# A change to a kernel

A Trainium2 kernel in Tile for eight cores. Each change is traced through the code before it is run; then its result is given, and at the end why.

## The inputs

From the reference program:

~~~python
kernel_name = 'mk_xattn_seq_d2_seqx_r4_8bc5f0'
~~~

The reference program's inputs, by name, type and shape, before any split over the cores:

~~~text
x: bfloat16 [16, 112, 256]
ctx_768: bfloat16 [16, 375, 192]
L0_xattn_ln1_g: bfloat16 [4, 256]
L0_xattn_ln1_b: bfloat16 [4, 256]
L0_xattn_w_qkv: bfloat16 [4, 256, 3072]
L0_xattn_w_sa_o: bfloat16 [4, 1024, 256]
L0_xattn_b_sa_o: bfloat16 [4, 256]
L0_xattn_ln2_g: bfloat16 [4, 256]
L0_xattn_ln2_b: bfloat16 [4, 256]
L0_xattn_w_q: bfloat16 [4, 256, 1024]
L0_xattn_w_kv: bfloat16 [4, 192, 2048]
L0_xattn_w_ca_o: bfloat16 [4, 1024, 256]
L0_xattn_b_ca_o: bfloat16 [4, 256]
L0_xattn_ln3_g: bfloat16 [4, 256]
L0_xattn_ln3_b: bfloat16 [4, 256]
L0_xattn_w_ff1: bfloat16 [4, 256, 1024]
L0_xattn_b_ff1: bfloat16 [4, 1024]
L0_xattn_w_ff2: bfloat16 [4, 1024, 256]
L0_xattn_b_ff2: bfloat16 [4, 256]
L1_xattn_W_proj: bfloat16 [192, 256]
L1_xattn_b_proj: bfloat16 [256]
L1_xattn_g_state: bfloat16 [256]
L1_xattn_beta_state: bfloat16 [256]
L1_xattn_g_input: bfloat16 [256]
L1_xattn_beta_input: bfloat16 [256]
L1_xattn_g_out: bfloat16 [256]
L1_xattn_beta_out: bfloat16 [256]
L1_xattn_W_u: bfloat16 [512, 256]
L1_xattn_b_u: bfloat16 [256]
L1_xattn_W_r: bfloat16 [512, 256]
L1_xattn_b_r: bfloat16 [256]
L1_xattn_W_n: bfloat16 [512, 256]
L1_xattn_b_n: bfloat16 [256]
~~~

## The kernel

This version passes the check below.

~~~python
import concourse.bass as bass
from concourse import mybir
from concourse.masks import make_identity
F = mybir.dt.float32
B = mybir.dt.bfloat16
AF = mybir.ActivationFunctionType
ALU = mybir.AluOpType
DEPTH, NB, N, S, D, CT, H, DH, MLP = 4, 2, 112, 375, 256, 192, 16, 64, 1024
INNER = H * DH
CH = 125
PADQ = 16
EPS = 1e-5
RLO, RHI = 1e-25, 1e25
def input_shard_spec():
    m = ("core_a", "core_b", "hbm")
    return {"x": (m, None, None), "ctx_768": (m, None, None)}
class Rot:
    def __init__(self, tiles):
        self.t, self.i = tiles, -1
    def next(self):
        self.i += 1
        return self.t[self.i % len(self.t)]
def kernel(tc, ins, outs):
    nc = tc.nc
    out = outs[0]
    L0 = lambda k: ins["L0_xattn_" + k]
    L1 = lambda k: ins["L1_xattn_" + k]
    kp = tc.sbuf_pool(name="keep", bufs=1)
    with kp as kp:
        K = {}
        with tc.sbuf_pool(name="const", bufs=1) as cp, tc.sbuf_pool(name="wp", bufs=1) as wp, \
                tc.sbuf_pool(name="wk", bufs=2) as wk, tc.psum_pool(name="ps", bufs=1) as pp:
            fast(tc, ins, L0, L1, K, kp, cp, wp, wk, pp)
        bad = nc.values_load(K["flag"][0:1, 0:1])
        with tc.If(bad != 0, preferred_fallthrough_block=False):
            with tc.sbuf_pool(name="sw", bufs=1) as wp, tc.sbuf_pool(name="sk", bufs=2) as wk, \
                    tc.psum_pool(name="sps", bufs=2) as pp:
                slow(tc, ins, L0, L1, K, wp, wk, pp)
        res, every = K["res"], K["every"]
        with tc.collective(replica_groups=[list(range(8))], shared_outs=[every[:]], sems=1) as cc:
            (recv,) = cc.sems
            cc.remote_dma_broadcast_einops(every[:], res[:].rearrange("p b d -> p (b d)"), remote_sem=recv, repeat="R p f -> S p R f")
            cc.wait_inc(recv, 16, acquire=[every[:]])
        nc.sync.dma_start(out=out.rearrange("(r b) n d -> n r b d", b=NB), in_=every[:].rearrange("p r (b d) -> p r b d", b=NB))
def fast(tc, ins, L0, L1, K, kp, cp, wp, wk, pp):
        nc = tc.nc
        def s_t():
            return pp.tile([128, 512], F, name="sc", tag="sc", bufs=3)
        def mm_t():
            return pp.tile([128, 512], F, name="ch", tag="ch", bufs=3)
        def f_t():
            return pp.tile([128, 512], F, name="fl", tag="fl", bufs=2)
        def o_t(shape, dt=F):
            return pp.tile(shape, dt, name="ch", tag="ch", bufs=3)
        ident = K["ident"] = kp.tile([128, 128], B, name="ident")
        make_identity(nc, ident[:])
        xr0 = K["xr0"] = kp.tile([N, NB, D], B, name="xr0")
        nc.sync.dma_start(out=xr0[:], in_=ins["x"].rearrange("b n d -> n b d"))
        cx = cp.tile([CH, NB, 3, CT], B, name="cx")
        for b in range(NB):
            nc.sync.dma_start(out=cx[:, b], in_=ins["ctx_768"][b].rearrange("(c p) d -> p c d", p=CH))
        rows = ["ln1_g", "ln1_b", "ln2_g", "ln2_b", "ln3_g", "ln3_b"]
        prow = cp.tile([128, 128], B, name="prow")
        nc.gpsimd.memset(prow[:], 0.0)
        pidx, r = K.setdefault("pidx", {}), 0
        for k in rows:
            nc.scalar.dma_start(out=prow[r:r + 8, :], in_=L0(k).rearrange("l (k p) -> (l k) p", p=128))
            pidx[k] = r
            r += 8
        nc.scalar.dma_start(out=prow[r:r + 32, :], in_=L0("b_ff1").rearrange("l (k p) -> (l k) p", p=128))
        pidx["b_ff1"] = r
        r += 32
        for k in ("b_proj", "g_state", "beta_state", "g_input", "beta_input", "b_r"):
            nc.scalar.dma_start(out=prow[r:r + 2, :], in_=L1(k).rearrange("(k p) -> k p", p=128))
            pidx[k] = r
            r += 2
        par = K["par"] = kp.tile([128, 128], F, name="par")
        def pcol(k, i):
            return par[:, pidx[k] + i:pidx[k] + i + 1]
        KK = {"sa_o": 8, "q": 2, "ca_o": 8, "ff1": 2, "ff2": 8}
        W = {}
        def load_qkv(l):
            W["qkv", l] = w = wp.tile([128, 2, 3 * INNER], B, name="w_qkv", bufs=2)
            src = L0("w_qkv")[l].rearrange("(k p) n -> p k n", p=128)
            for j in range(3):
                nc.sync.dma_start(out=w[:, :, j * INNER:(j + 1) * INNER], in_=src[:, :, j * INNER:(j + 1) * INNER])
        def load_kv(l):
            W["kv", l] = wkv[l % 2]
            src = L0("w_kv")[l]
            nc.sync.dma_start(out=wkv[l % 2][:, 0, :], in_=src[0:128, :])
            nc.sync.dma_start(out=wkv[l % 2][0:64, 1, :], in_=src[128:192, :])
        def load_w(nm, l):
            w = L0("w_" + nm)[l]
            W[nm, l] = wp.tile([128, KK[nm], w.shape[1]], B, name="w_" + nm)
            nc.sync.dma_start(out=W[nm, l][:], in_=w.rearrange("(k p) n -> p k n", p=128))
        used = {}
        def after(nm, l):
            used[nm, l] = used.get((nm, l), 0) + 1
            if used[nm, l] == NB and l + 1 < DEPTH:
                load_w(nm, l + 1)
        wkv = [cp.tile([128, 2, 2 * INNER], B, name=f"wkv{i}") for i in range(2)]
        for t in wkv:
            nc.vector.memset(t[64:128, 1, :], 0.0)
        load_qkv(0)
        load_kv(0)
        for nm in KK:
            load_w(nm, 0)
        load_qkv(1)
        load_kv(1)
        bias3 = K["bias3"] = {}
        for k in ("b_sa_o", "b_ca_o", "b_ff2"):
            bias3[k] = kp.tile([N, DEPTH * D], B, name="bc_" + k)
            nc.scalar.dma_start(out=bias3[k][:], in_=L0(k).rearrange("l d -> (l d)").partition_broadcast(N))
        bias1 = K["bias1"] = {}
        for k in ("g_out", "beta_out", "b_u", "b_n", "b_proj"):
            bias1[k] = kp.tile([128, D], B, name="bc1_" + k)
            nc.scalar.dma_start(out=bias1[k][:], in_=L1(k)[:].partition_broadcast(128))
        mhalf = K["mhalf"] = kp.tile([128, 1], F, name="mhalf")
        nc.gpsimd.memset(mhalf[:], -0.5)
        tp = o_t([128, 128], B)
        nc.tensor.transpose(tp[:], prow[:], ident[:])
        nc.vector.tensor_copy(par[:], tp[:])
        xs = []
        for b in range(NB):
            x = wk.tile([N, D], F, name=f"x{b}", tag=f"x{b}", bufs=2)
            nc.vector.tensor_copy(x[:], xr0[:, b])
            xs.append(x)
        ctxT = K["ctxT"] = kp.tile([128, 2, 768], B, name="ctxT")
        nc.gpsimd.memset(ctxT[:], 0.0)
        for b in range(NB):
            for c in range(3):
                t0 = b * S + c * CH
                tp = o_t([128, 256], B)
                nc.tensor.transpose(tp[:, 0:CH], cx[:, b, c, 0:128], ident[0:CH, 0:CH])
                nc.tensor.transpose(tp[0:64, 128:128 + CH], cx[:, b, c, 128:192], ident[0:CH, 0:CH])
                nc.vector.tensor_copy(ctxT[:, 0, t0:t0 + CH], tp[:, 0:CH])
                nc.scalar.copy(ctxT[0:64, 1, t0:t0 + CH], tp[0:64, 128:128 + CH])
        def rot(n, shape, name, dt=B, pad=None, ones=None):
            ts = []
            for i in range(n):
                t = cp.tile(shape, dt, name=f"{name}{i}")
                if pad is not None:
                    nc.gpsimd.memset(t[(slice(None),) + pad], 0.0)
                if ones is not None:
                    nc.gpsimd.memset(t[(slice(None),) + ones], 1.0)
                ts.append(t)
            return Rot(ts)
        hTs = [rot(3, [128, 2 * N + PADQ], f"hT{b}", pad=(slice(2 * N, None),)) for b in range(NB)]
        aTs = [rot(2, [128, 8 * N + PADQ], f"aT{b}", pad=(slice(8 * N, None),)) for b in range(NB)]
        qbs = [rot(2, [128, 16 * N], f"qb{b}", pad=(slice(None),)) for b in range(NB)]
        ks_ = [rot(1, [128, 8 * N + PADQ], f"ks{b}", pad=(slice(8 * N, None),)) for b in range(NB)]
        vss = [rot(1, [N, H, DH + 1], f"vs{b}", ones=(slice(None), slice(DH, None))) for b in range(NB)]
        e1s = [rot(3, [N, 4 * N + PADQ], f"e1{b}", pad=(slice(4 * N, None),)) for b in range(NB)]
        e2s = [rot(3, [CH, 12 * N + PADQ], f"e2{b}", pad=(slice(12 * N, None),)) for b in range(NB)]
        kTs = [cp.tile([128, 8, 384], B, name=f"kT{b}") for b in range(NB)]
        vcs = [cp.tile([CH, 3, H, DH + 1], B, name=f"vc{b}") for b in range(NB)]
        for b in range(NB):
            nc.gpsimd.memset(kTs[b][:, :, S:384], 0.0)
            nc.gpsimd.memset(vcs[b][:, :, :, DH:DH + 1], 1.0)
        def ln_stats(x):
            st = wk.tile([N, 6], F, name="st", bufs=4)
            mv = wk.tile([N, 2], F, name="mv", bufs=4)
            rs = wk.tile([N, 1], F, name="rs", bufs=4)
            nc.vector.bn_stats(st[:], x)
            nc.vector.bn_aggr(mv[:], st[:])
            nc.vector.tensor_scalar_add(mv[:, 1:2], mv[:, 1:2], EPS)
            nc.gpsimd.tensor_tensor(rs[:], mv[:, 1:2], mhalf[0:N], op=ALU.pow)
            return mv, rs
        def ln_T(b, x, g, bt, l):
            mv, rs = ln_stats(x[:])
            xn = wk.tile([N, D], B, name="xn", bufs=4)
            nc.vector.tensor_scalar(xn[:], x[:], mv[:, 0:1], rs[:], op0=ALU.subtract, op1=ALU.mult)
            return t_affine(b, xn, g, bt, l)
        def t_affine(b, xn, g, bt, l):
            hT = hTs[b].next()
            tp = o_t([128, 2, N], B)
            for k in range(2):
                nc.tensor.transpose(tp[:, k], xn[:, k * 128:(k + 1) * 128], ident[0:N, 0:N])
            for k in range(2):
                nc.vector.tensor_scalar(hT[:, k * N:(k + 1) * N], tp[:, k], pcol(g, 2 * l + k), pcol(bt, 2 * l + k),
                                        op0=ALU.mult, op1=ALU.add)
            return hT
        def ev(eng, o, i):
            if eng == "v":
                nc.vector.tensor_copy(o, i)
            else:
                nc.scalar.copy(o, i)
        def proj_T(w, hT, dst, engs, c0=0, bd=False):
            for g in range(2):
                ps = mm_t()
                for j in range(4):
                    m = g * 4 + j
                    for k in range(2):
                        nc.tensor.matmul(ps[:, j * N:(j + 1) * N], w[:, k, c0 + m * 128:c0 + (m + 1) * 128],
                                         hT[:, k * N:(k + 1) * N], start=k == 0, stop=k == 1)
                if bd:
                    d4 = dst[:, g * 8 * N:(g + 1) * 8 * N].rearrange("p (a i n) -> p a i n", i=2, n=N)
                    p3 = ps[:, 0:4 * N].rearrange("p (a n) -> p a n", n=N)
                    ev("v", d4[0:64, :, 0], p3[0:64])
                    ev("a", d4[64:128, :, 1], p3[64:128])
                else:
                    ev(engs[g % len(engs)], dst[:, g * 4 * N:(g + 1) * 4 * N], ps[:, 0:4 * N])
                yield 0.46
        def norm_group(O, attn, j, b, i):
            rc = rall[:, b, i * H + j * 4:i * H + j * 4 + 4]
            nc.vector.reciprocal(rc, O[0:N, :, DH])
            nc.vector.tensor_tensor(attn[:, j * 256:(j + 1) * 256].rearrange("p (h d) -> p h d", d=DH),
                                    O[0:N, :, 0:DH], rc.unsqueeze(2).to_broadcast([N, 4, DH]), op=ALU.mult)
        def attn_T(attn, aT, g, eng):
            tp = o_t([128, 4, N], B)
            for j in range(4):
                c = (g * 4 + j) * 128
                nc.tensor.transpose(tp[:, j], attn[:, c:c + 128], ident[0:N, 0:N])
            ev(eng, aT[:, g * 4 * N:(g + 1) * 4 * N].rearrange("p (a n) -> p a n", n=N), tp[:])
        def self_attn(b, q, kk, vs, aT, i):
            attn = wk.tile([N, INNER], B, name=f"attn{b}", bufs=2)
            for j in range(4):
                ps = s_t()
                e = e1s[b].next()
                for pl in range(2):
                    p = j * 2 + pl
                    nc.tensor.matmul(ps[:, pl * 2 * N:(pl + 1) * 2 * N], kk[:, p * N:p * N + 128],
                                     q[:, p * 2 * N:(p + 1) * 2 * N], start=True, stop=True)
                nc.scalar.activation(e[:, 0:4 * N], ps[0:N, 0:4 * N], AF.Exp, scale=0.125)
                O = o_t([128, 4, DH + 1])
                for hh in range(4):
                    nc.tensor.matmul(O[:, hh], e[:, hh * N:hh * N + 128], vs[:, j * 4 + hh], start=True, stop=True)
                norm_group(O, attn, j, b, i)
                yield 0.37
                if j % 2:
                    attn_T(attn, aT, j // 2, "a")
                    yield 0.23
        def cross_attn(b, q, kT, vc, aT, i):
            attn = wk.tile([N, INNER], B, name=f"attn{b}", bufs=2)
            for j in range(4):
                e = e2s[b].next()
                for u in range(3):
                    ps = s_t()
                    for v in range(2):
                        pl, c = (u * 2 + v) // 3, (u * 2 + v) % 3
                        p = j * 2 + pl
                        nc.tensor.matmul(ps[:, v * 2 * N:(v + 1) * 2 * N], kT[:, p, c * CH:c * CH + 128],
                                         q[:, p * 2 * N:(p + 1) * 2 * N], start=True, stop=True)
                    nc.scalar.activation(e[:, u * 4 * N:(u + 1) * 4 * N], ps[0:CH, 0:4 * N], AF.Exp, scale=0.125)
                    yield 0.23
                O = o_t([128, 4, DH + 1])
                for hh in range(4):
                    for c in range(3):
                        cc = (((hh // 2) * 3 + c) * 2 + hh % 2) * N
                        nc.tensor.matmul(O[:, hh], e[:, cc:cc + 128], vc[:, c, j * 4 + hh], start=c == 0, stop=c == 2)
                norm_group(O, attn, j, b, i)
                yield 0.4
                if j % 2:
                    attn_T(attn, aT, j // 2, "v")
                    yield 0.23
        def out_proj(aT, w, xb, b):
            ps = mm_t()
            for k in range(8):
                nc.tensor.matmul(ps[:, 0:D], aT[:, k * N:k * N + 128], w[:, k], start=k == 0, stop=k == 7)
            x = wk.tile([N, D], F, name=f"x{b}", tag=f"x{b}", bufs=2)
            nc.vector.tensor_tensor(x[:], ps[0:N, 0:D], xb[:], op=ALU.add)
            return x
        def add_bias(x, k, l):
            xb = wk.tile([N, D], F, name="xb", bufs=3)
            nc.gpsimd.tensor_tensor(xb[:], x[:], bias3[k][:, l * D:(l + 1) * D], op=ALU.add)
            return xb
        def kv_proj(l, b, w):
            kT, vc = kTs[b], vcs[b]
            for m in range(8):
                ps = f_t()
                for k in range(2):
                    nc.tensor.matmul(ps[:, 0:S], w[:, k, m * 128:(m + 1) * 128], ctxT[:, k, b * S:(b + 1) * S],
                                     start=k == 0, stop=k == 1)
                ev("a", kT[:, m, 0:S], ps[:, 0:S])
            for c in range(3):
                for hf in range(2):
                    ps = f_t()
                    for k in range(2):
                        t0 = b * S + c * CH
                        nc.tensor.matmul(ps[:], ctxT[:, k, t0:t0 + 128], w[:, k, INNER + hf * 512:INNER + (hf + 1) * 512],
                                         start=k == 0, stop=k == 1)
                    ev("v", vc[:, c, hf * 8:(hf + 1) * 8, 0:DH], ps[0:CH].rearrange("p (h d) -> p h d", d=DH))
        W1 = {}
        def load_w1():
            for k in ("W_proj", "W_u", "W_r", "W_n"):
                kk = 2 if k == "W_proj" else 4
                W1[k] = cp.tile([128, kk, D], B, name="w1_" + k)
                if k == "W_proj":
                    nc.gpsimd.memset(W1[k][:], 0.0)
                    nc.sync.dma_start(out=W1[k][:, 0], in_=L1(k)[0:128])
                    nc.sync.dma_start(out=W1[k][0:64, 1], in_=L1(k)[128:192])
                else:
                    nc.sync.dma_start(out=W1[k][:], in_=L1(k).rearrange("(k p) n -> p k n", p=128))
        def chain(b):
            x = xs[b]
            for l in range(DEPTH):
                if b == 0:
                    if 0 < l < DEPTH - 1:
                        load_qkv(l + 1)
                    if l == DEPTH - 1:
                        load_w1()
                w = W["qkv", l]
                hT = ln_T(b, x, "ln1_g", "ln1_b", l)
                xb = add_bias(x, "b_sa_o", l)
                yield 0.11
                q, kb, vs = qbs[b].next(), ks_[b].next(), vss[b].next()
                yield from proj_T(w, hT, q, "", bd=True)
                yield from proj_T(w, hT, kb, "av", c0=INNER)
                for hf in range(2):
                    ps = mm_t()
                    for k in range(2):
                        nc.tensor.matmul(ps[:], hT[:, k * N:k * N + 128], w[:, k, 2 * INNER + hf * 512:2 * INNER + (hf + 1) * 512],
                                         start=k == 0, stop=k == 1)
                    ev("v", vs[:, hf * 8:(hf + 1) * 8, 0:DH], ps[0:N].rearrange("p (h d) -> p h d", d=DH))
                    yield 0.53
                aT = aTs[b].next()
                yield from self_attn(b, q, kb, vs, aT, 2 * l)
                x = out_proj(aT, W["sa_o", l], xb, b)
                after("sa_o", l)
                yield 1.05
                kv_proj(l, b, W["kv", l])
                if b == NB - 1 and l + 2 < DEPTH:
                    load_kv(l + 2)
                hT = ln_T(b, x, "ln2_g", "ln2_b", l)
                xb = add_bias(x, "b_ca_o", l)
                yield 0.11
                q = qbs[b].next()
                yield from proj_T(W["q", l], hT, q, "", bd=True)
                after("q", l)
                aT = aTs[b].next()
                yield from cross_attn(b, q, kTs[b], vcs[b], aT, 2 * l + 1)
                x = out_proj(aT, W["ca_o", l], xb, b)
                after("ca_o", l)
                yield 1.05
                hT = ln_T(b, x, "ln3_g", "ln3_b", l)
                xb = add_bias(x, "b_ff2", l)
                yield 0.11
                gT = aTs[b].next()
                for g in range(2):
                    ps = mm_t()
                    for j in range(4):
                        m = g * 4 + j
                        for k in range(2):
                            nc.tensor.matmul(ps[:, j * N:(j + 1) * N], W["ff1", l][:, k, m * 128:(m + 1) * 128],
                                             hT[:, k * N:(k + 1) * N], start=k == 0, stop=k == 1)
                    for j in range(4):
                        m = g * 4 + j
                        nc.scalar.activation(gT[:, m * N:(m + 1) * N], ps[:, j * N:(j + 1) * N], AF.Gelu,
                                             bias=pcol("b_ff1", l * 8 + m))
                after("ff1", l)
                yield 0.94
                x = out_proj(gT, W["ff2", l], xb, b)
                after("ff2", l)
                yield 1.05
            yield from final(b, x)
        res = K["res"] = kp.tile([N, NB, D], B, name="res")
        K["every"] = kp.tile([N, 8, NB * D], B, name="every")
        NR = DEPTH * 2 * H + 1
        rall = cp.tile([N, NB, NR], F, name="rall")
        ones = cp.tile([N, 1], B, name="ones")
        nc.vector.memset(ones[:], 1.0)
        tok = [cp.tile([CH, 3, D + 1], B, name=f"tok{b}") for b in range(NB)]
        tokT = [cp.tile([128, 2, 384], B, name=f"tokT{b}") for b in range(NB)]
        def final(b, x):
            nc.gpsimd.memset(tokT[b][:, :, S:384], 0.0)
            nc.gpsimd.memset(tok[b][:, :, D:D + 1], 1.0)
            for m in range(2):
                ps = f_t()
                for k in range(2):
                    nc.tensor.matmul(ps[:, 0:S], W1["W_proj"][:, k, m * 128:(m + 1) * 128], ctxT[:, k, b * S:(b + 1) * S],
                                     start=k == 0, stop=k == 1)
                nc.vector.tensor_scalar_add(tokT[b][:, m, 0:S], ps[:, 0:S], pcol("b_proj", m))
            for c in range(3):
                ps = f_t()
                t0 = b * S + c * CH
                for k in range(2):
                    nc.tensor.matmul(ps[:, 0:D], ctxT[:, k, t0:t0 + 128], W1["W_proj"][:, k, :], start=k == 0, stop=k == 1)
                nc.vector.tensor_tensor(tok[b][:, c, 0:D], ps[0:CH, 0:D], bias1["b_proj"][0:CH], op=ALU.add)
            xh = wk.tile([N, D], B, name="xh")
            nc.vector.tensor_copy(xh[:], x[:])
            tp = o_t([128, 2, N], B)
            for k in range(2):
                nc.tensor.transpose(tp[:, k], xh[:, k * 128:(k + 1) * 128], ident[0:N, 0:N])
            xT = wk.tile([128, 2, N], B, name="xT")
            nc.vector.tensor_copy(xT[:], tp[:])
            psT = ln_T(b, x, "g_state", "beta_state", 0)
            ps = mm_t()
            for c in range(3):
                for k in range(2):
                    nc.tensor.matmul(ps[:, c * N:(c + 1) * N], tokT[b][:, k, c * CH:c * CH + 128], xT[:, k],
                                     start=k == 0, stop=k == 1)
            e = e2s[b].next()
            nc.scalar.activation(e[:, 0:3 * N], ps[0:CH, 0:3 * N], AF.Exp, scale=1.0 / 16.0)
            O = o_t([128, D + 1])
            for c in range(3):
                nc.tensor.matmul(O[:], e[:, c * N:c * N + 128], tok[b][:, c], start=c == 0, stop=c == 2)
            rc = rall[:, b, NR - 1:NR]
            nc.vector.reciprocal(rc, O[0:N, D:D + 1])
            rt = wk.tile([N, D], F, name="rt")
            nc.vector.tensor_scalar_mul(rt[:], O[0:N, 0:D], rc)
            inT = ln_T(b, rt, "g_input", "beta_input", 0)
            cat = [psT[:, 0:128], psT[:, N:N + 128], inT[:, 0:128], inT[:, N:N + 128]]
            pr = mm_t()
            for m in range(2):
                for k in range(4):
                    nc.tensor.matmul(pr[:, m * N:(m + 1) * N], W1["W_r"][:, k, m * 128:(m + 1) * 128], cat[k][:, 0:N],
                                     start=k == 0, stop=k == 3)
            pu = mm_t()
            for k in range(4):
                nc.tensor.matmul(pu[:, 0:D], cat[k], W1["W_u"][:, k], start=k == 0, stop=k == 3)
            rr = wk.tile([128, 2 * N], F, name="rr")
            hb = wk.tile([128, 2], F, name="hb")
            nc.vector.tensor_scalar_mul(hb[:], par[:, pidx["b_r"]:pidx["b_r"] + 2], 0.5)
            for m in range(2):
                nc.scalar.activation(rr[:, m * N:(m + 1) * N], pr[:, m * N:(m + 1) * N], AF.Tanh, bias=hb[:, m:m + 1], scale=0.5)
            nc.vector.tensor_scalar(rr[:], rr[:], 0.5, 0.5, op0=ALU.mult, op1=ALU.add)
            rp = hTs[b].next()
            nc.vector.tensor_tensor(rp[:, 0:2 * N], rr[:], psT[:, 0:2 * N], op=ALU.mult)
            cat2 = [rp[:, 0:128], rp[:, N:N + 128], cat[2], cat[3]]
            pn = mm_t()
            for k in range(4):
                nc.tensor.matmul(pn[:, 0:D], cat2[k], W1["W_n"][:, k], start=k == 0, stop=k == 3)
            zu = wk.tile([N, D], F, name="zu")
            nc.vector.tensor_tensor(zu[:], pu[0:N, 0:D], bias1["b_u"][0:N], op=ALU.add)
            nc.scalar.activation(zu[:], zu[:], AF.Tanh, scale=0.5)
            zn = wk.tile([N, D], F, name="zn")
            nc.vector.tensor_tensor(zn[:], pn[0:N, 0:D], bias1["b_n"][0:N], op=ALU.add)
            nc.scalar.activation(zn[:], zn[:], AF.Tanh)
            nc.vector.tensor_tensor(zn[:], zn[:], x[:], op=ALU.subtract)
            nc.vector.scalar_tensor_tensor(zn[:], zu[:], 1.0, zn[:], op0=ALU.add, op1=ALU.mult)
            nc.vector.scalar_tensor_tensor(zn[:], zn[:], 0.5, x[:], op0=ALU.mult, op1=ALU.add)
            mv, rs = ln_stats(zn[:])
            nc.vector.tensor_scalar(zn[:], zn[:], mv[:, 0:1], rs[:], op0=ALU.subtract, op1=ALU.mult)
            nc.vector.tensor_tensor(zn[:], zn[:], bias1["g_out"][0:N], op=ALU.mult)
            nc.vector.tensor_tensor(res[:, b], zn[:], bias1["beta_out"][0:N], op=ALU.add)
            yield 1.0
        gens = [chain(b) for b in range(NB)]
        vt = [0.0, 7.0]
        live = [0, 1]
        while live:
            b = min(live, key=lambda i: vt[i])
            try:
                vt[b] += next(gens[b])
            except StopIteration:
                live.remove(b)
        ok = wk.tile([N, NB * NR], F, name="ok")
        rf = rall[:].rearrange("p b r -> p (b r)")
        nc.vector.scalar_tensor_tensor(ok[:], rf, RLO, rf, op0=ALU.max, op1=ALU.is_equal)
        nc.vector.scalar_tensor_tensor(ok[:], rf, RHI, ok[:], op0=ALU.is_le, op1=ALU.mult)
        okr = wk.tile([N, 1], B, name="okr")
        nc.vector.tensor_reduce(okr[:], ok[:], axis=mybir.AxisListType.X, op=ALU.min)
        pf = o_t([128, 8])
        nc.tensor.matmul(pf[0:1, 0:1], okr[:], ones[:], start=True, stop=True)
        flag = K["flag"] = kp.tile([1, 1], mybir.dt.int32, name="flag")
        nc.vector.tensor_scalar(flag[:], pf[0:1, 0:1], N - 0.5, None, op0=ALU.is_lt)
def slow(tc, ins, L0, L1, K, wp, wk, pp):
    nc = tc.nc
    ident, par, pidx, ctxT, bias3, bias1 = (K[k] for k in ("ident", "par", "pidx", "ctxT", "bias3", "bias1"))
    AX = mybir.AxisListType.X
    def ps():
        return pp.tile([128, 512], F, name="pm", tag="pm")
    def transp(dst, src, n, m):
        t = pp.tile([128, 128], B, name="pt", tag="pt")
        nc.tensor.transpose(t[0:m, 0:n], src, ident[0:n, 0:n])
        nc.vector.tensor_copy(dst, t[0:m, 0:n])
    def load(w, kk, name):
        t = wp.tile([128, kk, w.shape[1]], B, name=name)
        if w.shape[0] % 128:
            nc.vector.memset(t[64:128, kk - 1, :], 0.0)
            for k in range(kk):
                r = min(128, w.shape[0] - k * 128)
                nc.sync.dma_start(out=t[0:r, k], in_=w[k * 128:k * 128 + r])
        else:
            nc.sync.dma_start(out=t[:], in_=w.rearrange("(k p) n -> p k n", p=128))
        return t
    def ln(x, dst):
        st = wk.tile([N, 6], F, name="st")
        mv = wk.tile([N, 2], F, name="mv")
        rs = wk.tile([N, 1], F, name="rs")
        nc.vector.bn_stats(st[:], x)
        nc.vector.bn_aggr(mv[:], st[:])
        nc.vector.tensor_scalar_add(mv[:, 1:2], mv[:, 1:2], EPS)
        nc.gpsimd.tensor_tensor(rs[:], mv[:, 1:2], K["mhalf"][0:N], op=ALU.pow)
        nc.vector.tensor_scalar(dst, x, mv[:, 0:1], rs[:], op0=ALU.subtract, op1=ALU.mult)
    def ln_T(x, g, bt, l, name):
        xn = wk.tile([N, D], B, name="xn")
        ln(x, xn[:])
        hT = wk.tile([128, 2, N], B, name=name)
        for k in range(2):
            transp(hT[:, k], xn[:, k * 128:(k + 1) * 128], N, 128)
            c, d = pidx[g] + 2 * l + k, pidx[bt] + 2 * l + k
            nc.vector.tensor_scalar(hT[:, k], hT[:, k], par[:, c:c + 1], par[:, d:d + 1], op0=ALU.mult, op1=ALU.add)
        return hT
    def mm(dst, lhs, rhs, kk):
        for k in range(kk):
            nc.tensor.matmul(dst, lhs(k), rhs(k), start=k == 0, stop=k == kk - 1)
    def soft(s, nk, scale, vfun, dst, nd):
        mx = wk.tile([N, 1], F, name="mx")
        sm = wk.tile([N, 1], F, name="sm")
        e = wk.tile([N, 384], B, name="e")
        nc.vector.tensor_reduce(mx[:], s, axis=AX, op=ALU.max)
        nc.vector.tensor_scalar_mul(mx[:], mx[:], -scale)
        nc.scalar.activation(e[:, 0:nk], s, AF.Exp, bias=mx[:], scale=scale, accum_out=sm[:])
        nc.vector.reciprocal(sm[:], sm[:])
        ch = CH if nk == S else nk
        eT = wk.tile([128, 3, N], B, name="eT")
        O = ps()
        for c in range(nk // ch):
            transp(eT[0:ch, c], e[:, c * ch:(c + 1) * ch], N, ch)
        mm(O[0:N, 0:nd], lambda c: eT[0:ch, c], vfun, nk // ch)
        nc.vector.tensor_scalar_mul(dst, O[0:N, 0:nd], sm[:])
    def attn_out(qT, kT, nk, v, w, x, bias):
        a = wk.tile([N, INNER], B, name="a")
        for h in range(H):
            o, p = (h % 2) * 64, h // 2
            s = ps()
            nc.tensor.matmul(s[0:N, 0:nk], qT[o:o + 64, p], kT[o:o + 64, p, 0:nk], start=True, stop=True)
            soft(s[0:N, 0:nk], nk, 0.125, lambda c: v[:, c, h * DH:(h + 1) * DH], a[:, h * DH:(h + 1) * DH], DH)
        aT = wk.tile([128, 8, N], B, name="aT")
        for k in range(8):
            transp(aT[:, k], a[:, k * 128:(k + 1) * 128], N, 128)
        return resid(aT, w, x, bias)
    def resid(aT, w, x, bias):
        o = ps()
        mm(o[0:N, 0:D], lambda k: aT[:, k], lambda k: w[:, k], 8)
        y = wk.tile([N, D], F, name="x", bufs=3)
        nc.vector.tensor_tensor(y[:], o[0:N, 0:D], x[:], op=ALU.add)
        nc.vector.tensor_tensor(y[:], y[:], bias, op=ALU.add)
        return y
    def proj_T(w, hT, c0, name):
        t = wk.tile([128, 8, N], B, name=name)
        for m in range(8):
            o = ps()
            mm(o[:, 0:N], lambda k: w[:, k, c0 + m * 128:c0 + (m + 1) * 128], lambda k: hT[:, k], 2)
            nc.vector.tensor_copy(t[:, m], o[:, 0:N])
        return t
    xs = []
    for b in range(NB):
        x = wk.tile([N, D], F, name="x", bufs=3)
        nc.vector.tensor_copy(x[:], K["xr0"][:, b])
        xs.append(x)
    for l in range(DEPTH):
        bl = lambda k: bias3[k][:, l * D:(l + 1) * D]
        wqkv = load(L0("w_qkv")[l], 2, "wqkv")
        wkv = load(L0("w_kv")[l], 2, "wkv")
        wl = {k: load(L0("w_" + k)[l], kk, "w" + k) for k, kk in (("sa_o", 8), ("q", 2), ("ca_o", 8), ("ff1", 2), ("ff2", 8))}
        for b in range(NB):
            x, t0 = xs[b], b * S
            hT = ln_T(x[:], "ln1_g", "ln1_b", l, "hT")
            qT = proj_T(wqkv, hT, 0, "qT")
            kT = proj_T(wqkv, hT, INNER, "kT")
            v = wk.tile([N, 1, INNER], B, name="v")
            for hf in range(2):
                o = ps()
                c0 = 2 * INNER + hf * 512
                mm(o[0:N], lambda k: hT[:, k], lambda k: wqkv[:, k, c0:c0 + 512], 2)
                nc.vector.tensor_copy(v[:, 0, hf * 512:(hf + 1) * 512], o[0:N])
            x = attn_out(qT, kT, N, v, wl["sa_o"], x, bl("b_sa_o"))
            hT = ln_T(x[:], "ln2_g", "ln2_b", l, "hT")
            qT = proj_T(wl["q"], hT, 0, "qT")
            kc = wk.tile([128, 8, S], B, name="kc", bufs=1)
            vc = wk.tile([CH, 3, INNER], B, name="vc", bufs=1)
            for m in range(8):
                o = ps()
                mm(o[:, 0:S], lambda k: wkv[:, k, m * 128:(m + 1) * 128], lambda k: ctxT[:, k, t0:t0 + S], 2)
                nc.vector.tensor_copy(kc[:, m], o[:, 0:S])
            for c in range(3):
                for hf in range(2):
                    o = ps()
                    c0 = INNER + hf * 512
                    mm(o[0:CH], lambda k: ctxT[:, k, t0 + c * CH:t0 + (c + 1) * CH], lambda k: wkv[:, k, c0:c0 + 512], 2)
                    nc.vector.tensor_copy(vc[:, c, hf * 512:(hf + 1) * 512], o[0:CH])
            x = attn_out(qT, kc, S, vc, wl["ca_o"], x, bl("b_ca_o"))
            hT = ln_T(x[:], "ln3_g", "ln3_b", l, "hT")
            gT = wk.tile([128, 8, N], B, name="gT")
            for m in range(8):
                o = ps()
                mm(o[:, 0:N], lambda k: wl["ff1"][:, k, m * 128:(m + 1) * 128], lambda k: hT[:, k], 2)
                c = pidx["b_ff1"] + l * 8 + m
                nc.scalar.activation(gT[:, m], o[:, 0:N], AF.Gelu, bias=par[:, c:c + 1])
            xs[b] = resid(gT, wl["ff2"], x, bl("b_ff2"))
    w1 = {k: load(L1(k), kk, "w1" + k) for k, kk in (("W_proj", 2), ("W_u", 4), ("W_r", 4), ("W_n", 4))}
    for b in range(NB):
        x, t0 = xs[b], b * S
        tokT = wk.tile([128, 2, S], B, name="tokT")
        tok = wk.tile([CH, 3, D], B, name="tok")
        for m in range(2):
            o = ps()
            mm(o[:, 0:S], lambda k: w1["W_proj"][:, k, m * 128:(m + 1) * 128], lambda k: ctxT[:, k, t0:t0 + S], 2)
            c = pidx["b_proj"] + m
            nc.vector.tensor_scalar_add(tokT[:, m], o[:, 0:S], par[:, c:c + 1])
        for c in range(3):
            o = ps()
            mm(o[0:CH, 0:D], lambda k: ctxT[:, k, t0 + c * CH:t0 + (c + 1) * CH], lambda k: w1["W_proj"][:, k], 2)
            nc.vector.tensor_tensor(tok[:, c], o[0:CH, 0:D], bias1["b_proj"][0:CH], op=ALU.add)
        xh = wk.tile([N, D], B, name="xh")
        nc.vector.tensor_copy(xh[:], x[:])
        xT = wk.tile([128, 2, N], B, name="xT")
        for k in range(2):
            transp(xT[:, k], xh[:, k * 128:(k + 1) * 128], N, 128)
        s = ps()
        mm(s[0:N, 0:S], lambda k: xT[:, k], lambda k: tokT[:, k], 2)
        rt = wk.tile([N, D], F, name="rt")
        soft(s[0:N, 0:S], S, 1.0 / 16.0, lambda c: tok[:, c], rt[:], D)
        psT = ln_T(x[:], "g_state", "beta_state", 0, "psT")
        inT = ln_T(rt[:], "g_input", "beta_input", 0, "inT")
        cat = lambda k: (psT if k < 2 else inT)[:, k % 2]
        rp = wk.tile([128, 2, N], B, name="rp")
        hb = wk.tile([128, 2], F, name="hb")
        nc.vector.tensor_scalar_mul(hb[:], par[:, pidx["b_r"]:pidx["b_r"] + 2], 0.5)
        for m in range(2):
            o = ps()
            mm(o[:, 0:N], lambda k: w1["W_r"][:, k, m * 128:(m + 1) * 128], cat, 4)
            r = wk.tile([128, N], F, name="r")
            nc.scalar.activation(r[:], o[:, 0:N], AF.Tanh, bias=hb[:, m:m + 1], scale=0.5)
            nc.vector.tensor_scalar(r[:], r[:], 0.5, 0.5, op0=ALU.mult, op1=ALU.add)
            nc.vector.tensor_tensor(rp[:, m], r[:], psT[:, m], op=ALU.mult)
        u = wk.tile([N, D], F, name="u")
        o = ps()
        mm(o[0:N, 0:D], cat, lambda k: w1["W_u"][:, k], 4)
        nc.vector.tensor_tensor(u[:], o[0:N, 0:D], bias1["b_u"][0:N], op=ALU.add)
        nc.scalar.activation(u[:], u[:], AF.Tanh, scale=0.5)
        z = wk.tile([N, D], F, name="z")
        o = ps()
        mm(o[0:N, 0:D], lambda k: (rp if k < 2 else inT)[:, k % 2], lambda k: w1["W_n"][:, k], 4)
        nc.vector.tensor_tensor(z[:], o[0:N, 0:D], bias1["b_n"][0:N], op=ALU.add)
        nc.scalar.activation(z[:], z[:], AF.Tanh)
        nc.vector.tensor_tensor(z[:], z[:], x[:], op=ALU.subtract)
        nc.vector.scalar_tensor_tensor(z[:], u[:], 1.0, z[:], op0=ALU.add, op1=ALU.mult)
        nc.vector.scalar_tensor_tensor(z[:], z[:], 0.5, x[:], op0=ALU.mult, op1=ALU.add)
        ln(z[:], z[:])
        nc.vector.tensor_tensor(z[:], z[:], bias1["g_out"][0:N], op=ALU.mult)
        nc.vector.tensor_tensor(K["res"][:, b], z[:], bias1["beta_out"][0:N], op=ALU.add)
~~~

## The check

Each version is built for the chip and then run in the instruction-level simulator with its race detector on. The run must end, and the outputs must be finite and agree with the reference within bounds. A version can fail by a data race, a semaphore race, a deadlock, NaN or inf, wrong values, a read of memory that it has not written, or a refusal by the build. The simulator fills memory that was never written with NaN and refuses most reads of bytes that still belong to an earlier tile. Tile gives a tile its slot at its first write; tiles of one tag take their slots in the order in which the code first writes them, while other ready work may be reordered; a deadlock over slots is found when the kernel is built. The race detector takes semaphore waits and drains, with what follows from them, as order. Queue order serves between TensorE's matmuls and transposes, except in the row-tile case below; on another engine it does not order a compute instruction's write after an earlier compute instruction's read, whatever the distance. It also counts as data races, when nothing orders them, two engines on one PSUM bank and 32-partition quadrant, reads included; two matmuls from different row tiles of one tiling mode into one bank and quadrant; and two Pool instructions in which different Q7 cores both read or both write the same 16 partitions, the cores being counted from each operand's start partition. A wait on an engine's compute instruction covers its earlier compute instructions. Most reads of SBUF or PSUM bytes last written under another tensor's name are refused, padding included.

## Change 1, to the kernel above

~~~diff
--- before.py
+++ after.py
@@ -10,6 +10,7 @@
 CH = 125
 PADQ = 16
 EPS = 1e-5
+HP, LP = 60, -200
 RLO, RHI = 1e-25, 1e25
 def input_shard_spec():
     m = ("core_a", "core_b", "hbm")
@@ -54,29 +55,36 @@
             return pp.tile(shape, dt, name="ch", tag="ch", bufs=3)
         ident = K["ident"] = kp.tile([128, 128], B, name="ident")
         make_identity(nc, ident[:])
+        mhalf = K["mhalf"] = kp.tile([128, 1], F, name="mhalf")
+        nc.gpsimd.memset(mhalf[:], -0.5)
         xr0 = K["xr0"] = kp.tile([N, NB, D], B, name="xr0")
+        cx = cp.tile([CH, NB, 3, CT], B, name="cx")
         nc.sync.dma_start(out=xr0[:], in_=ins["x"].rearrange("b n d -> n b d"))
-        cx = cp.tile([CH, NB, 3, CT], B, name="cx")
-        for b in range(NB):
-            nc.sync.dma_start(out=cx[:, b], in_=ins["ctx_768"][b].rearrange("(c p) d -> p c d", p=CH))
-        rows = ["ln1_g", "ln1_b", "ln2_g", "ln2_b", "ln3_g", "ln3_b"]
-        prow = cp.tile([128, 128], B, name="prow")
-        nc.gpsimd.memset(prow[:], 0.0)
-        pidx, r = K.setdefault("pidx", {}), 0
-        for k in rows:
-            nc.scalar.dma_start(out=prow[r:r + 8, :], in_=L0(k).rearrange("l (k p) -> (l k) p", p=128))
-            pidx[k] = r
-            r += 8
-        nc.scalar.dma_start(out=prow[r:r + 32, :], in_=L0("b_ff1").rearrange("l (k p) -> (l k) p", p=128))
-        pidx["b_ff1"] = r
-        r += 32
-        for k in ("b_proj", "g_state", "beta_state", "g_input", "beta_input", "b_r"):
-            nc.scalar.dma_start(out=prow[r:r + 2, :], in_=L1(k).rearrange("(k p) -> k p", p=128))
-            pidx[k] = r
-            r += 2
-        par = K["par"] = kp.tile([128, 128], F, name="par")
-        def pcol(k, i):
-            return par[:, pidx[k] + i:pidx[k] + i + 1]
+        nc.sync.dma_start(out=cx[:, 0], in_=ins["ctx_768"][0].rearrange("(c p) d -> p c d", p=CH))
+        lnp = [("ln1_g", 8), ("ln1_b", 8)]
+        rest = [("ln2_g", 8), ("ln2_b", 8), ("ln3_g", 8), ("ln3_b", 8), ("b_ff1", 32), ("b_proj", 2), ("g_state", 2),
+                ("beta_state", 2), ("g_input", 2), ("beta_input", 2), ("b_r", 2)]
+        pidx = {}
+        def load_rows(ks, name):
+            n = sum(c for _, c in ks)
+            prow = cp.tile([n, 128], B, name="prow" + name)
+            pt = kp.tile([128, n], F, name="par" + name)
+            r = 0
+            for k, c in ks:
+                src = L0(k).rearrange("l (k p) -> (l k) p", p=128) if c >= 8 else L1(k).rearrange("(k p) -> k p", p=128)
+                nc.sync.dma_start(out=prow[r:r + c, :], in_=src)
+                pidx[k] = (pt, r)
+                r += c
+            return prow, pt, n
+        def turn_rows(prow, pt, n):
+            tp = o_t([128, 128], B)
+            nc.tensor.transpose(tp[:, 0:n], prow[:], ident[0:n, 0:n])
+            nc.vector.tensor_copy(pt[:], tp[:, 0:n])
+        def pcol(k, i, n=1):
+            t, r = pidx[k]
+            return t[:, r + i:r + i + n]
+        K["pcol"] = pcol
+        rowsA = load_rows(lnp, "a")
         KK = {"sa_o": 8, "q": 2, "ca_o": 8, "ff1": 2, "ff2": 8}
         W = {}
         def load_qkv(l):
@@ -99,61 +107,72 @@
             if used[nm, l] == NB and l + 1 < DEPTH:
                 load_w(nm, l + 1)
         wkv = [cp.tile([128, 2, 2 * INNER], B, name=f"wkv{i}") for i in range(2)]
-        for t in wkv:
-            nc.vector.memset(t[64:128, 1, :], 0.0)
-        load_qkv(0)
-        load_kv(0)
-        for nm in KK:
-            load_w(nm, 0)
+        nc.vector.memset(wkv[0][64:128, 1, :], 0.0)
+        for hf in range(2):
+            cs = slice(hf * INNER, (hf + 1) * INNER)
+            nc.sync.dma_start(out=wkv[0][:, 0, cs], in_=L0("w_kv")[0][0:128, cs])
+            nc.sync.dma_start(out=wkv[0][0:64, 1, cs], in_=L0("w_kv")[0][128:192, cs])
+            if hf == 0:
+                load_qkv(0)
+        W["kv", 0] = wkv[0]
+        nc.sync.dma_start(out=cx[:, 1], in_=ins["ctx_768"][1].rearrange("(c p) d -> p c d", p=CH))
+        bias3 = K["bias3"] = {}
+        bias1 = K["bias1"] = {}
+        def load_bias3(k):
+            bias3[k] = kp.tile([N, DEPTH * D], B, name="bc_" + k)
+            nc.sync.dma_start(out=bias3[k][:], in_=L0(k).rearrange("l d -> (l d)").partition_broadcast(N))
+        load_w("sa_o", 0)
+        load_bias3("b_sa_o")
+        rowsB = load_rows(rest, "b")
+        load_w("q", 0)
+        load_w("ca_o", 0)
+        load_bias3("b_ca_o")
+        load_w("ff1", 0)
+        load_w("ff2", 0)
+        load_bias3("b_ff2")
         load_qkv(1)
+        nc.vector.memset(wkv[1][64:128, 1, :], 0.0)
         load_kv(1)
-        bias3 = K["bias3"] = {}
-        for k in ("b_sa_o", "b_ca_o", "b_ff2"):
-            bias3[k] = kp.tile([N, DEPTH * D], B, name="bc_" + k)
-            nc.scalar.dma_start(out=bias3[k][:], in_=L0(k).rearrange("l d -> (l d)").partition_broadcast(N))
-        bias1 = K["bias1"] = {}
         for k in ("g_out", "beta_out", "b_u", "b_n", "b_proj"):
             bias1[k] = kp.tile([128, D], B, name="bc1_" + k)
-            nc.scalar.dma_start(out=bias1[k][:], in_=L1(k)[:].partition_broadcast(128))
-        mhalf = K["mhalf"] = kp.tile([128, 1], F, name="mhalf")
-        nc.gpsimd.memset(mhalf[:], -0.5)
-        tp = o_t([128, 128], B)
-        nc.tensor.transpose(tp[:], prow[:], ident[:])
-        nc.vector.tensor_copy(par[:], tp[:])
+            nc.sync.dma_start(out=bias1[k][:], in_=L1(k)[:].partition_broadcast(128))
+        turn_rows(*rowsA)
         xs = []
         for b in range(NB):
             x = wk.tile([N, D], F, name=f"x{b}", tag=f"x{b}", bufs=2)
             nc.vector.tensor_copy(x[:], xr0[:, b])
             xs.append(x)
         ctxT = K["ctxT"] = kp.tile([128, 2, 768], B, name="ctxT")
-        nc.gpsimd.memset(ctxT[:], 0.0)
-        for b in range(NB):
+        nc.vector.memset(ctxT[64:128, 1, :], 0.0)
+        nc.vector.memset(ctxT[:, :, 2 * S:768], 0.0)
+        def ctx_T(b):
             for c in range(3):
                 t0 = b * S + c * CH
                 tp = o_t([128, 256], B)
                 nc.tensor.transpose(tp[:, 0:CH], cx[:, b, c, 0:128], ident[0:CH, 0:CH])
                 nc.tensor.transpose(tp[0:64, 128:128 + CH], cx[:, b, c, 128:192], ident[0:CH, 0:CH])
                 nc.vector.tensor_copy(ctxT[:, 0, t0:t0 + CH], tp[:, 0:CH])
-                nc.scalar.copy(ctxT[0:64, 1, t0:t0 + CH], tp[0:64, 128:128 + CH])
-        def rot(n, shape, name, dt=B, pad=None, ones=None):
+                nc.vector.tensor_copy(ctxT[0:64, 1, t0:t0 + CH], tp[0:64, 128:128 + CH])
+        def rot(n, shape, name, dt=B, pad=None, ones=None, eng=nc.gpsimd):
             ts = []
             for i in range(n):
                 t = cp.tile(shape, dt, name=f"{name}{i}")
                 if pad is not None:
-                    nc.gpsimd.memset(t[(slice(None),) + pad], 0.0)
+                    eng.memset(t[(slice(None),) + pad], 0.0)
                 if ones is not None:
                     nc.gpsimd.memset(t[(slice(None),) + ones], 1.0)
                 ts.append(t)
             return Rot(ts)
         hTs = [rot(3, [128, 2 * N + PADQ], f"hT{b}", pad=(slice(2 * N, None),)) for b in range(NB)]
         aTs = [rot(2, [128, 8 * N + PADQ], f"aT{b}", pad=(slice(8 * N, None),)) for b in range(NB)]
-        qbs = [rot(2, [128, 16 * N], f"qb{b}", pad=(slice(None),)) for b in range(NB)]
+        qbs = [rot(2, [128, 16 * N], f"qb{b}", pad=(slice(None),), eng=nc.vector) for b in range(NB)]
         ks_ = [rot(1, [128, 8 * N + PADQ], f"ks{b}", pad=(slice(8 * N, None),)) for b in range(NB)]
         vss = [rot(1, [N, H, DH + 1], f"vs{b}", ones=(slice(None), slice(DH, None))) for b in range(NB)]
         e1s = [rot(3, [N, 4 * N + PADQ], f"e1{b}", pad=(slice(4 * N, None),)) for b in range(NB)]
         e2s = [rot(3, [CH, 12 * N + PADQ], f"e2{b}", pad=(slice(12 * N, None),)) for b in range(NB)]
         kTs = [cp.tile([128, 8, 384], B, name=f"kT{b}") for b in range(NB)]
         vcs = [cp.tile([CH, 3, H, DH + 1], B, name=f"vc{b}") for b in range(NB)]
+        ctx_T(0)
         for b in range(NB):
             nc.gpsimd.memset(kTs[b][:, :, S:384], 0.0)
             nc.gpsimd.memset(vcs[b][:, :, :, DH:DH + 1], 1.0)
@@ -167,10 +186,11 @@
             nc.gpsimd.tensor_tensor(rs[:], mv[:, 1:2], mhalf[0:N], op=ALU.pow)
             return mv, rs
         def ln_T(b, x, g, bt, l):
-            mv, rs = ln_stats(x[:])
-            xn = wk.tile([N, D], B, name="xn", bufs=4)
-            nc.vector.tensor_scalar(xn[:], x[:], mv[:, 0:1], rs[:], op0=ALU.subtract, op1=ALU.mult)
-            return t_affine(b, xn, g, bt, l)
+            with tc.high_priority(offset=HP):
+                mv, rs = ln_stats(x[:])
+                xn = wk.tile([N, D], B, name="xn", bufs=4)
+                nc.vector.tensor_scalar(xn[:], x[:], mv[:, 0:1], rs[:], op0=ALU.subtract, op1=ALU.mult)
+                return t_affine(b, xn, g, bt, l)
         def t_affine(b, xn, g, bt, l):
             hT = hTs[b].next()
             tp = o_t([128, 2, N], B)
@@ -293,6 +313,8 @@
                     nc.sync.dma_start(out=W1[k][:], in_=L1(k).rearrange("(k p) n -> p k n", p=128))
         def chain(b):
             x = xs[b]
+            if b:
+                ctx_T(b)
             for l in range(DEPTH):
                 if b == 0:
                     if 0 < l < DEPTH - 1:
@@ -302,6 +324,12 @@
                 w = W["qkv", l]
                 hT = ln_T(b, x, "ln1_g", "ln1_b", l)
                 xb = add_bias(x, "b_sa_o", l)
+                if l == 0:
+                    with tc.high_priority(offset=LP // 4):
+                        kv_proj(l, b, W["kv", l])
+                    if b:
+                        load_kv(2)
+                        turn_rows(*rowsB)
                 yield 0.11
                 q, kb, vs = qbs[b].next(), ks_[b].next(), vss[b].next()
                 yield from proj_T(w, hT, q, "", bd=True)
@@ -318,9 +346,6 @@
                 x = out_proj(aT, W["sa_o", l], xb, b)
                 after("sa_o", l)
                 yield 1.05
-                kv_proj(l, b, W["kv", l])
-                if b == NB - 1 and l + 2 < DEPTH:
-                    load_kv(l + 2)
                 hT = ln_T(b, x, "ln2_g", "ln2_b", l)
                 xb = add_bias(x, "b_ca_o", l)
                 yield 0.11
@@ -332,6 +357,11 @@
                 x = out_proj(aT, W["ca_o", l], xb, b)
                 after("ca_o", l)
                 yield 1.05
+                if l + 1 < DEPTH:
+                    with tc.high_priority(offset=LP):
+                        kv_proj(l + 1, b, W["kv", l + 1])
+                    if b == NB - 1 and l + 3 < DEPTH:
+                        load_kv(l + 3)
                 hT = ln_T(b, x, "ln3_g", "ln3_b", l)
                 xb = add_bias(x, "b_ff2", l)
                 yield 0.11
@@ -410,7 +440,7 @@
                 nc.tensor.matmul(pu[:, 0:D], cat[k], W1["W_u"][:, k], start=k == 0, stop=k == 3)
             rr = wk.tile([128, 2 * N], F, name="rr")
             hb = wk.tile([128, 2], F, name="hb")
-            nc.vector.tensor_scalar_mul(hb[:], par[:, pidx["b_r"]:pidx["b_r"] + 2], 0.5)
+            nc.vector.tensor_scalar_mul(hb[:], pcol("b_r", 0, 2), 0.5)
             for m in range(2):
                 nc.scalar.activation(rr[:, m * N:(m + 1) * N], pr[:, m * N:(m + 1) * N], AF.Tanh, bias=hb[:, m:m + 1], scale=0.5)
             nc.vector.tensor_scalar(rr[:], rr[:], 0.5, 0.5, op0=ALU.mult, op1=ALU.add)
@@ -455,7 +485,7 @@
         nc.vector.tensor_scalar(flag[:], pf[0:1, 0:1], N - 0.5, None, op0=ALU.is_lt)
 def slow(tc, ins, L0, L1, K, wp, wk, pp):
     nc = tc.nc
-    ident, par, pidx, ctxT, bias3, bias1 = (K[k] for k in ("ident", "par", "pidx", "ctxT", "bias3", "bias1"))
+    ident, pcol, ctxT, bias3, bias1 = (K[k] for k in ("ident", "pcol", "ctxT", "bias3", "bias1"))
     AX = mybir.AxisListType.X
     def ps():
         return pp.tile([128, 512], F, name="pm", tag="pm")
@@ -488,8 +518,7 @@
         hT = wk.tile([128, 2, N], B, name=name)
         for k in range(2):
             transp(hT[:, k], xn[:, k * 128:(k + 1) * 128], N, 128)
-            c, d = pidx[g] + 2 * l + k, pidx[bt] + 2 * l + k
-            nc.vector.tensor_scalar(hT[:, k], hT[:, k], par[:, c:c + 1], par[:, d:d + 1], op0=ALU.mult, op1=ALU.add)
+            nc.vector.tensor_scalar(hT[:, k], hT[:, k], pcol(g, 2 * l + k), pcol(bt, 2 * l + k), op0=ALU.mult, op1=ALU.add)
         return hT
     def mm(dst, lhs, rhs, kk):
         for k in range(kk):
@@ -576,8 +605,7 @@
             for m in range(8):
                 o = ps()
                 mm(o[:, 0:N], lambda k: wl["ff1"][:, k, m * 128:(m + 1) * 128], lambda k: hT[:, k], 2)
-                c = pidx["b_ff1"] + l * 8 + m
-                nc.scalar.activation(gT[:, m], o[:, 0:N], AF.Gelu, bias=par[:, c:c + 1])
+                nc.scalar.activation(gT[:, m], o[:, 0:N], AF.Gelu, bias=pcol("b_ff1", l * 8 + m))
             xs[b] = resid(gT, wl["ff2"], x, bl("b_ff2"))
     w1 = {k: load(L1(k), kk, "w1" + k) for k, kk in (("W_proj", 2), ("W_u", 4), ("W_r", 4), ("W_n", 4))}
     for b in range(NB):
@@ -587,8 +615,7 @@
         for m in range(2):
             o = ps()
             mm(o[:, 0:S], lambda k: w1["W_proj"][:, k, m * 128:(m + 1) * 128], lambda k: ctxT[:, k, t0:t0 + S], 2)
-            c = pidx["b_proj"] + m
-            nc.vector.tensor_scalar_add(tokT[:, m], o[:, 0:S], par[:, c:c + 1])
+            nc.vector.tensor_scalar_add(tokT[:, m], o[:, 0:S], pcol("b_proj", m))
         for c in range(3):
             o = ps()
             mm(o[0:CH, 0:D], lambda k: ctxT[:, k, t0 + c * CH:t0 + (c + 1) * CH], lambda k: w1["W_proj"][:, k], 2)
@@ -607,7 +634,7 @@
         cat = lambda k: (psT if k < 2 else inT)[:, k % 2]
         rp = wk.tile([128, 2, N], B, name="rp")
         hb = wk.tile([128, 2], F, name="hb")
-        nc.vector.tensor_scalar_mul(hb[:], par[:, pidx["b_r"]:pidx["b_r"] + 2], 0.5)
+        nc.vector.tensor_scalar_mul(hb[:], pcol("b_r", 0, 2), 0.5)
         for m in range(2):
             o = ps()
             mm(o[:, 0:N], lambda k: w1["W_r"][:, k, m * 128:(m + 1) * 128], cat, 4)
~~~

### Trace

1. The hunks in order.
 - New constants `HP, LP = 60, -200`.
 - `mhalf` moves up. The single `prow`/`par` pair becomes `load_rows`/`turn_rows`, with tiles `prowa`/`para` and `prowb`/`parb`, and `pcol` looks up a tile and a row.
 - The loads are reordered on the sync queue, and `wkv[0]` is filled in halves.
 - The full `memset` of `ctxT` is replaced by two partial ones. The context transposes become `ctx_T(b)`, and `rot` gains `eng`.
 - `ln_T` gets a priority.
 - `chain(1)` calls `ctx_T(1)`, `load_kv(2)` and `turn_rows(*rowsB)`. `kv_proj` moves one layer ahead.
 - `slow` uses `pcol`.

2. Row tables. `lnp` gives n = 16. `rest` gives 4·8 + 32 + 6·2 = 76. Both are below 128, so `prow[:]` is [76, 128], and `tp[:, 0:n]` with `ident[0:n, 0:n]` agrees with it. Every row of `prow` is loaded, so the removed `memset` is not needed there. In `src`, c >= 8 selects L0 and c = 2 selects L1, which matches the names. The shapes close.

3. `wkv` versions. Does `W["kv", 2]` exist when chain 0 wants it, and is any weight overwritten early? `load_kv(2)` writes `wkv[0]` after `kv_proj(0, 1)` in the code, and chain 0 issued `kv_proj(0, 0)` before that. `load_kv(3)` writes `wkv[1]` in chain 1 at l = 0, after `kv_proj(1, 1)`, and chain 0 is ahead with `kv_proj(1, 0)`. Chain 0 reads version 2 at the end of cross attention in l = 1 and version 3 in l = 2. One layer costs over 12 units and the offset between chains is 7, so the keys exist. The upper halves `[64:128, 1, :]` are zeroed once and the loads never touch them. This closes.

4. `kTs[b]`/`vcs[b]` are single buffers. `kv_proj(l + 1, b, ...)` stands after `cross_attn` of layer l and before that of layer l + 1, so in code order the writes follow the last reads. Tile tracks these dependencies, and the priority only moves ready work. The `fl` tiles are still first written in code order, and every dependence points backwards. No cycle shows.

5. `ctxT` before the first `kv_proj`. The old code zeroed the whole [128, 2, 768] tile and transposed both batches first. The new writers before the chains start are:
 - `nc.vector.memset(ctxT[64:128, 1, :], 0.0)`
 - `nc.vector.memset(ctxT[:, :, 2 * S:768], 0.0)`, columns 750 to 767
 - `ctx_T(0)`, columns 0–124, 125–249 and 250–374 on plane 0 (all partitions) and plane 1 (partitions 0 to 63)

 Columns 375 to 749 of plane 0, and of plane 1 in partitions 0 to 63, are written only by `ctx_T(1)`, at the head of `chain(1)`.

6. Does anything of batch 0 read past column 374? The K part reads `ctxT[:, k, b * S:(b + 1) * S]`, columns 0 to 374, all written. The V part takes `ctxT[:, k, t0:t0 + 128]`:
 - c = 0: columns 0 to 127, written.
 - c = 1: t0 = 125, columns 125 to 252, written.
 - c = 2: t0 = 250, columns 250 to 377.

 Columns 375, 376 and 377 belong to batch 1. Output partitions 125 to 127 are not copied out (`ps[0:CH]`), so no value would be spoiled, but the matmul does read those bytes.

7. Could `ctx_T(1)` come before that read? The driver starts with `vt = [0.0, 7.0]`, so `chain(0)` runs first. `kv_proj(0, 0, ...)` stands in its first segment, before `yield 0.11`. `chain(1)` has not begun, so `ctx_T(1)` is later in the code. Tile makes the later write wait for the earlier read and not the reverse, so those bytes are unwritten when TensorE reads them. The negative priority cannot turn a read-then-write pair around. The suspicion follows through to a read of never-written memory on every schedule.

8. For batch 1, c = 2, t0 = 625 and the read covers columns 625 to 752. Columns 750 to 752 are zeroed on both planes. Only batch 0 is affected.

9. `parb`. Its only writer is `turn_rows(*rowsB)`, in chain 1 at l = 0. Does chain 0 read it earlier? Chain 0's virtual time in layer 0:
 - 0.11
 - plus 0.92 (q) = 1.03
 - plus 0.92 (k) = 1.95
 - plus 1.06 (v) = 3.01
 - plus 4·0.37 + 2·0.23 = 1.94 gives 4.95
 - plus 1.05 after `out_proj` gives 6.00

 Since 6.00 < 7.0, chain 0 is picked again and runs `ln_T(b, x, "ln2_g", "ln2_b", l)`. Its `t_affine` reads `pcol("ln2_g", ...)` from `parb`. Chain 0 reaches 6.11, 6.57, then 7.03, and only then does chain 1 start and write `parb`. This is a second read before any write, and this one would feed real values.

10. `para` is written by `turn_rows(*rowsA)` before the chains start, so `ln1_g` and `ln1_b` are sound. `mhalf`, `bias3` and `bias1` are also written before their readers in the code.

11. Engine legality. `memset` on VectorE into SBUF is legal. The second `ctxT` evacuation moves from ScalarE to VectorE, reads bf16 from PSUM and writes SBUF, and the PSUM page of the Trainium skill allows VectorE to read PSUM in any dtype. Whether `tc.high_priority` accepts a negative offset is not shown by any printed line, so nothing rests on it.

12. Weighing. Two faults of one kind are certain in program order: `ctxT` columns 375 to 377 read by batch 0's last V chunk in `kv_proj(0, 0)`, and `parb` read by batch 0's ln2. The first comes earlier in the code and its tile already has a slot, so the simulator should stop on a read of unwritten bytes. A less likely outcome is that the build objects to `parb`, read before the first write that gives it a slot. The forecast is an unwritten-memory read.

Verdict before the run: it reads memory that it has not written, or goes out of bounds (chance of passing: 2 in 100).

### Result

The version read memory that it had not written, or went out of bounds.

~~~text
concourse.bass_interp.WorkerFailure: Worker process crashed during simulation: 1 (exit code 1), 2 (exit code 1), 3 (exit code 1), 4 (exit code 1), 5 (exit code 1), 6 (exit code 1), 7 (exit code 1), 8 (exit code 1)
Worker 1 raised RuntimeError: Attempt to read data for sbuf tensor ctxT_189 (id: 33) accessed memory that's partially uninitialized
(The other workers' errors are in this exception's `raised`, and on stderr.)
~~~

## Trying a fix

Steps 6 and 7 found this fault: `ctxT` in the message is the tile whose columns 375 to 377 the V part reads with `t0 = 250`. They need a defined value, while `ctx_T(1)` stays late. Step 9's read of `parb` is the same slip and needs an earlier `turn_rows`.

~~~diff
--- before.py
+++ after.py
@@ -146,4 +146,5 @@
         nc.vector.memset(ctxT[64:128, 1, :], 0.0)
         nc.vector.memset(ctxT[:, :, 2 * S:768], 0.0)
+        nc.vector.memset(ctxT[:, :, S:S + 3], 0.0)
         def ctx_T(b):
             for c in range(3):
@@ -330,4 +331,5 @@
                     if b:
                         load_kv(2)
+                    else:
                         turn_rows(*rowsB)
                 yield 0.11
~~~

The new `memset` gives both planes values before `kv_proj(0, 0, ...)`; `ctx_T(1)` later overwrites them, after that read. `turn_rows(*rowsB)` now stands in chain 0 before ln2, the first reader of `parb`, and after the loads of `prowb`. It takes one `ch` tile earlier, and its dependences all point backwards, so no slot cycle shows. No tile is added. What remains is a fault in the changed priorities or weight loads that the crash hid; none was found. Chance of passing: 88 in 100.

The patched version passed the check.

The run confirms that the two edits together pass the check (the patched version was not run on a chip). They cure both reads; neither edit was run alone. The added `memset` changes no value that is used, so for `ctxT` it only satisfies the check; the moved `turn_rows` makes batch 0's ln2 read real parameters. `ctx_T(1)` overwrites the three columns on plane 0 and in partitions 0 to 63 of plane 1; partitions 64 to 127 of plane 1 stay zero. The late turn of `rowsB` is given up: it now stands at the head of chain 0, though just before ln2 would do. For `ctxT`, the V matmuls could instead read `t0:t0 + CH` into `ps[0:CH]`.

## Why change 1 failed

The rule comes from the check: a matmul's read of bytes never written is refused, even where the result is dropped. Before the change, `nc.gpsimd.memset(ctxT[:], 0.0)` and both batches' transposes stood ahead of the chains.

On a chip this read alone would spoil nothing: columns of the stationary operand become output partitions 125–127, and `ps[0:CH]` drops them. The unwritten `parb` would scale batch 0's real activations.

The trace in hindsight. The forecast was right, by the right cause. Steps 5 to 7 decided it, and they hold.

Step 9's second fault was not reached by the first run; it rests on the code. The patched version runs `turn_rows(*rowsB)` in chain 0 before ln2, so it lacks that fault. Step 11 left open whether a negative `tc.high_priority` offset is accepted; the failing version was built and reached the simulator with those lines in it, and the patched version passed with them, so it is.

To carry over. When a whole-tile memset is narrowed and part of the fill is moved into a later generator, list the columns each padded 128-wide read touches and check that each has a writer earlier in the order in which the generators really run. Do the same for every tile whose only writer moves into a generator.
